# A change to a kernel

A Trainium2 kernel in Tile for eight cores. Each change is traced through the code before it is run; then its result is given, and at the end why.

## The inputs

The reference program's inputs, by name, type and shape, before any split over the cores:

~~~text
L0_attn_x: bfloat16 [4, 1024, 128]
L0_attn_ln_g: bfloat16 [128]
L0_attn_ln_b: bfloat16 [128]
L0_attn_Wq: bfloat16 [128, 128]
L0_attn_bq: bfloat16 [128]
L0_attn_Wk: bfloat16 [128, 128]
L0_attn_bk: bfloat16 [128]
L0_attn_Wv: bfloat16 [128, 128]
L0_attn_bv: bfloat16 [128]
L0_ffn_g_shared: bfloat16 [128]
L0_ffn_W1_s: bfloat16 [2, 128, 512]
L0_ffn_b1_s: bfloat16 [2, 512]
L0_ffn_W2_s: bfloat16 [2, 512, 128]
L0_ffn_b2_s: bfloat16 [2, 128]
L0_ffn_g_routed: bfloat16 [128]
L0_ffn_W1_r: bfloat16 [8, 128, 512]
L0_ffn_b1_r: bfloat16 [8, 512]
L0_ffn_W2_r: bfloat16 [8, 512, 128]
L0_ffn_b2_r: bfloat16 [8, 128]
L0_ffn_centroids: bfloat16 [128, 8]
~~~

## The kernel

This version passes the check below.

~~~python
import concourse.bass as bass
from concourse import mybir
from concourse.masks import make_identity
F32 = mybir.dt.float32
FR = mybir.dt.float32r
BF16 = mybir.dt.bfloat16
I32 = mybir.dt.int32
U32 = mybir.dt.uint32
ALU = mybir.AluOpType
AF = mybir.ActivationFunctionType
AX = mybir.AxisListType
G = 4
WARM = 10
EG = 6
SCALE = 1.0 / (8.0 ** 0.5)
L_LO, L_HI = 2.0 ** -60, 2.0 ** 100
EPS = 1e-5
RMS_EPS = 1.1920928955078125e-07
E_CONST = 2.718281828459045
def input_shard_spec():
    return {"L0_attn_x": (("core_a", "core_b"), None, None)}
def flat(ap):
    return ap.rearrange("p a b -> p (a b)")
def kernel(tc, ins, outs):
    nc = tc.nc
    with (
        tc.sbuf_pool(name="const", bufs=1) as cp,
        tc.sbuf_pool(name="work", bufs=1) as wp,
        tc.psum_pool(name="ps", bufs=1) as pp,
    ):
        with tc.manual_schedule():
            _body(tc, nc, ins, outs[0], cp, wp, pp)
def _body(tc, nc, ins, out, cp, wp, pp):
    x = ins["L0_attn_x"][0]
    pid = nc.partition_id()
    half = pid & 1
    DV, PO, AC, PE = nc.vector, nc.gpsimd, nc.scalar, nc.tensor
    x_sb = cp.tile([128, 8, 128], BF16, name="x_sb")
    xo_sb = cp.tile([128, 4, 128], BF16, name="xo_sb")
    wq_raw = cp.tile([128, 128], BF16, name="wq_raw")
    wk_raw = cp.tile([128, 128], BF16, name="wk_raw")
    wv = cp.tile([128, 128], BF16, name="wv")
    brow_raw = cp.tile([1, 2, 128], BF16, name="brow_raw")
    colb = cp.tile([128, 4], BF16, name="colb")
    g0b = cp.tile([128, 2], BF16, name="g0b")
    bv_bc = cp.tile([128, 128], BF16, name="bv_bc")
    w1 = cp.tile([128, 10, 512], BF16, name="w1")
    w1z = cp.tile([128, 10, 512], BF16, name="w1z")
    w1p = cp.tile([128, 10, 512], BF16, name="w1p")
    w2 = cp.tile([128, 10, 4, 128], BF16, name="w2")
    b2 = cp.tile([10, 128], BF16, name="b2")
    cent_b = cp.tile([128, 8], BF16, name="cent_b")
    xr = x.rearrange("(t p) d -> p t d", p=128)
    nc.sync.dma_start(out=x_sb[:, 0:4, :], in_=xr[:, 0:4, :])
    nc.scalar.dma_start(out=x_sb[:, 4:8, :], in_=xr[:, 4:8, :])
    AC.preload_act_table_set("natural_log_exp_and_others")
    sy = nc.sync.dma_start
    sy(out=wk_raw[:], in_=ins["L0_attn_Wk"][:, :])
    sy(out=wq_raw[:], in_=ins["L0_attn_Wq"][:, :])
    sy(out=colb[:, 0:1], in_=ins["L0_attn_ln_g"][:, None])
    sy(out=colb[:, 1:2], in_=ins["L0_attn_ln_b"][:, None])
    sy(out=brow_raw[:, 0, :], in_=ins["L0_attn_bq"][None, :])
    sy(out=brow_raw[:, 1, :], in_=ins["L0_attn_bk"][None, :])
    sy(out=wv[:], in_=ins["L0_attn_Wv"][:, :])
    sy(out=bv_bc[:], in_=ins["L0_attn_bv"][None, :].broadcast_to([128, 128]))
    sy(out=colb[:, 2:3], in_=ins["L0_ffn_g_shared"][:, None])
    sy(out=colb[:, 3:4], in_=ins["L0_ffn_g_routed"][:, None])
    sy(out=g0b[:, 0:1], in_=ins["L0_ffn_g_shared"][None, 0:1].broadcast_to([128, 1]))
    sy(out=g0b[:, 1:2], in_=ins["L0_ffn_g_routed"][None, 0:1].broadcast_to([128, 1]))
    for nm, lo, hi in (("s", 0, 2), ("r", 2, 10)):
        a = ins["L0_ffn_W1_" + nm]
        sy(out=w1[:, lo:hi, :], in_=a.rearrange("e c h -> c e h"))
        sy(out=w1z[:, lo:hi, :], in_=a.rearrange("e c h -> c e h")[0:1, :, :].broadcast_to([128, hi - lo, 512]))
    sy(
        out=xo_sb[:],
        in_=x[bass.ds(half * 512, 512), :].rearrange("(t p) d -> p t d", p=128),
    )
    sy(out=w2[:, 0:2, :, :], in_=ins["L0_ffn_W2_s"].rearrange("e (a p) c -> p e a c", p=128))
    sy(out=w2[:, 2:10, :, :], in_=ins["L0_ffn_W2_r"].rearrange("e (a p) c -> p e a c", p=128))
    sy(out=b2[0:8, :], in_=ins["L0_ffn_b2_r"][:, :])
    sy(out=b2[8:10, :], in_=ins["L0_ffn_b2_s"][:, :])
    sy(out=cent_b[:], in_=ins["L0_ffn_centroids"][:, :])
    idb = cp.tile([128, 128], BF16, name="idb")
    idf = cp.tile([128, 128], F32, name="idf")
    idr = cp.tile([128, 128], FR, name="idr")
    wqp = cp.tile([128, 16, 32], FR, name="wqp")
    wkp = cp.tile([128, 16, 32], FR, name="wkp")
    wvr = cp.tile([128, 128], FR, name="wvr")
    brow = cp.tile([1, 2, 16, 32], BF16, name="brow")
    ones = cp.tile([1, 2], BF16, name="ones")
    col = cp.tile([128, 4], F32, name="col")
    g0f = cp.tile([128, 2], F32, name="g0f")
    qkb = cp.tile([128, 2, 4], F32, name="qkb")
    vaug = cp.tile([128, 8, 16, 32], BF16, name="vaug")
    lall = cp.tile([128, 2, 4, 2, 4], F32, name="lall")
    iota8 = cp.tile([128, 2, 8], F32, name="iota8")
    iota8i = cp.tile([128, 2, 8], I32, name="iota8i")
    expc = cp.tile([128, 16], F32, name="expc")
    mhalf = cp.tile([128, 2], F32, name="mhalf")
    ones2 = cp.tile([128, 2], F32, name="ones2")
    qp = cp.tile([128, G, 512], FR, name="qp")
    kp = cp.tile([128, G, 1024], FR, name="kp")
    xnT = cp.tile([128, 1024], FR, name="xnT")
    y_tok = cp.tile([128, 4, 128], F32, name="y_tok")
    flag = cp.tile([1, 1], I32, name="flag")
    warm = cp.tile([128, 512], BF16, name="warm")
    DV.memset(warm[:], 0.0)
    DV.memset(ones[:], 1.0)
    DV.memset(brow[:], 0.0)
    DV.memset(brow[:, 1, :, 8:9], 1.0)
    make_identity(nc, idb[:])
    PO.memset(wkp[:].bitcast(F32), 0.0)
    PO.memset(wqp[:].bitcast(F32), 0.0)
    make_identity(nc, idf[:])
    PO.memset(vaug[:, :, :, 9:32], 0.0)
    PO.memset(vaug[:, :, :, 8:9], 1.0)
    PO.memset(expc[:], E_CONST)
    PO.memset(ones2[:], 1.0)
    PO.memset(mhalf[:], -0.5)
    PO.iota(iota8i[:], pattern=[[0, 2], [1, 8]], base=0, channel_multiplier=0)
    PO.tensor_copy(iota8[:], iota8i[:])
    z = wp.tile([128, 8, 128], FR, name="z")
    st1 = wp.tile([128, 8, 6], F32, name="st1")
    mv1 = wp.tile([128, 8, 2], F32, name="mv1")
    r1 = wp.tile([128, 8], F32, name="r1")
    nmr = wp.tile([128, 8], F32, name="nmr")
    def stats1(hh):
        sl = slice(4 * hh, 4 * hh + 4)
        for t in range(4 * hh, 4 * hh + 4):
            DV.bn_stats(st1[:, t, :], x_sb[:, t, :])
        for t in range(4 * hh, 4 * hh + 4):
            DV.bn_aggr(mv1[:, t, :], st1[:, t, :])
        DV.tensor_scalar(r1[:, sl], mv1[:, sl, 1], 1.0 + EPS, EPS * EPS, ALU.mult, ALU.add)
    def rstd1(hh):
        sl = slice(4 * hh, 4 * hh + 4)
        AC.activation(r1[:, sl], r1[:, sl], AF.Ln)
        AC.activation(r1[:, sl], r1[:, sl], AF.Exp, scale=-0.5)
    def z_act(t):
        AC.activation(z[:, t, :], x_sb[:, t, :], AF.Identity, scale=r1[:, t : t + 1], bias=nmr[:, t : t + 1])
    stats1(0)
    rstd1(0)
    for t in range(4, 8):
        DV.bn_stats(st1[:, t, :], x_sb[:, t, :])
    DV.scalar_tensor_tensor(nmr[:, 0:4], mv1[:, 0:4, 0], -1.0, r1[:, 0:4], ALU.mult, ALU.mult)
    z_act(0)
    for t in range(4, 8):
        DV.bn_aggr(mv1[:, t, :], st1[:, t, :])
    DV.tensor_scalar(r1[:, 4:8], mv1[:, 4:8, 1], 1.0 + EPS, EPS * EPS, ALU.mult, ALU.add)
    z_act(1)
    rstd1(1)
    z_act(2)
    DV.tensor_copy(idr[:], idb[:])
    DV.tensor_copy(wkp[:, :, 0:8], wk_raw[:].rearrange("p (h d) -> p h d", d=8))
    DV.tensor_copy(col[:, 0:2], colb[:, 0:2])
    for t in (3, 4, 5, 6, 7):
        DV.tensor_scalar(z[:, t, :], x_sb[:, t, :], mv1[:, t, 0:1], r1[:, t : t + 1], ALU.subtract, ALU.mult)
    for i in (1, 0):
        DV.tensor_copy(brow[:, i, :, 0:8], brow_raw[:, i, :].rearrange("p (h d) -> p h d", d=8))
    DV.tensor_copy(wqp[:, :, 0:8], wq_raw[:].rearrange("p (h d) -> p h d", d=8))
    def stile():
        return pp.tile([128, 2, 512], F32, name="s", tag="s", bufs=3)
    def mtile(dt=F32):
        return pp.tile([128, 512 * 4 // mybir.dt.size(dt)], dt, name="m", tag="m", bufs=1)
    def ytile():
        return pp.tile([128, 512], F32, name="y", tag="y", bufs=1)
    wps = stile()
    for _ in range(WARM):
        PE.matmul(wps[:, 0, :], lhsT=warm[:, 0:128], rhs=warm[:], start=True, stop=True)
    tx = stile()
    for t in range(8):
        PE.matmul(tx[:, t // 4, (t % 4) * 128 : (t % 4) * 128 + 128], lhsT=z[:, t, :], rhs=idr[:], start=True, stop=True)
    bq = mtile()
    for i in range(2):
        for g in range(G):
            c = 2 * (4 * i + g)
            PE.matmul(bq[:, c : c + 2], lhsT=flat(brow[:, i, 4 * g : 4 * g + 4, :]), rhs=ones[:], start=True, stop=True)
    AC.activation(xnT[:, 0:512], tx[:, 0, :], AF.Identity, scale=col[:, 0:1], bias=col[:, 1:2])
    DV.tensor_scalar(xnT[:, 512:1024], tx[:, 1, :], col[:, 0:1], col[:, 1:2], ALU.mult, ALU.add)
    DV.tensor_copy(
        qkb[:].rearrange("p i g -> p (i g)"), bq[:, 0:16].rearrange("p (k two) -> p k two", two=2)[:, :, 0]
    )
    def project(ps, g, i, lo, n, eng):
        wpad = (wqp, wkp)[i]
        dst = (qp, kp)[i][:, g, lo : lo + n]
        rhs = xnT[:, bass.ds(half * 512 + lo, n)] if i == 0 else xnT[:, lo : lo + n]
        PE.matmul(ps, lhsT=flat(wpad[:, 4 * g : 4 * g + 4, :]), rhs=rhs, start=True, stop=True)
        b = qkb[:, i, g : g + 1]
        if eng is AC:
            AC.activation(dst, ps, AF.Identity, bias=b)
        else:
            DV.tensor_scalar(dst, ps, b, None, ALU.add)
    def values(k):
        vp = mtile()
        for u in range(4):
            t = 4 * k + u
            PE.matmul(vp[:, u * 128 : u * 128 + 128], lhsT=xnT[:, t * 128 : t * 128 + 128], rhs=wvr[:], start=True, stop=True)
        for u in range(0, 4, 2):
            t = 4 * k + u
            DV.tensor_tensor(
                vaug[:, t : t + 2, :, 0:8],
                vp[:, u * 128 : u * 128 + 256].rearrange("p (u h d) -> p u h d", u=2, d=8),
                bv_bc[:].rearrange("p (h d) -> p h d", d=8).unsqueeze(1).broadcast_to([128, 2, 16, 8]),
                ALU.add,
            )
    quads = [(hf, g, k) for hf in range(2) for g in range(G) for k in range(4)]
    NQ = len(quads)
    ptile = {}
    yt = {}
    def scores(q):
        hf, g, k = quads[q]
        s = [stile(), stile()]
        for u in range(2):
            kt = 2 * k + u
            for j in range(4):
                PE.matmul(
                    s[j // 2][:, j % 2, u * 256 : u * 256 + 256],
                    lhsT=kp[32 * j : 32 * j + 32, g, kt * 128 : kt * 128 + 128],
                    rhs=qp[32 * j : 32 * j + 32, g, hf * 256 : hf * 256 + 256],
                    start=True,
                    stop=True,
                    tile_position=(32 * j, 0),
                )
        p = wp.tile([128, 4, 512], BF16, name="p", tag="p", bufs=4)
        for c in range(2):
            AC.activation(p[:, 2 * c : 2 * c + 2, :], s[c][:], AF.Exp, scale=SCALE)
        ptile[q] = p
    def av(q):
        hf, g, k = quads[q]
        if k == 0:
            yt[hf, g] = ytile()
        for u in range(2):
            kt = 2 * k + u
            for j in range(4):
                PE.matmul(
                    yt[hf, g][32 * j : 32 * j + 32, 0:256],
                    lhsT=vaug[:, kt, 4 * g + j, :],
                    rhs=ptile[q][:, j, u * 256 : u * 256 + 256],
                    start=(kt == 0),
                    stop=(kt == 7),
                    tile_position=(0, 32 * j),
                )
        if k == 3:
            finish_a(hf, g)
    def finish_a(hf, g):
        yT = wp.tile([128, 256], F32, name="yT", tag="yT", bufs=2)
        DV.tensor_copy(yT[:], yt[hf, g][:, 0:256])
        yt[hf, g] = yT
    def finish_b(hf, g):
        yT = yt[hf, g]
        tp = mtile()
        for t in range(2):
            PE.transpose(tp[:, t * 128 : t * 128 + 128], yT[:, t * 128 : t * 128 + 128], idf[:])
        tv = tp[:, 0:256].rearrange("p (t j r) -> p t j r", t=2, r=32)
        lv = lall[:, hf, g, :, :]
        rc = wp.tile([128, 2, 4], F32, name="rc", tag="rc", bufs=2)
        DV.reciprocal(rc[:], tv[:, :, :, 8])
        dst = y_tok[:, 2 * hf : 2 * hf + 2, 32 * g : 32 * g + 32]
        DV.tensor_tensor(
            dst.rearrange("p t (j d) -> p t j d", d=8),
            tv[:, :, :, 0:8],
            rc[:].unsqueeze(3).broadcast_to([128, 2, 4, 8]),
            ALU.mult,
        )
        DV.tensor_copy(lv, tv[:, :, :, 8])
        DV.tensor_tensor(dst, dst, xo_sb[:, 2 * hf : 2 * hf + 2, 32 * g : 32 * g + 32], ALU.add)
    vd = {}
    def verdict_a():
        lf = lall[:].rearrange("p a b c d -> p (a b c d)")
        m = wp.tile([128, 64], F32, name="gm")
        mn = wp.tile([128, 1], F32, name="gmn")
        DV.tensor_single_scalar(m[:], lf, L_LO, ALU.is_ge)
        DV.scalar_tensor_tensor(m[:], lf, L_HI, m[:], ALU.is_le, ALU.mult)
        DV.tensor_reduce(mn[:], m[:], AX.X, ALU.min)
        vd[0] = mn
    def verdict_b():
        mn = vd[0]
        tot = mtile()
        PE.matmul(tot[0:1, 0:2], lhsT=mn[:], rhs=ones2[:], start=True, stop=True)
        vd[0] = tot
    def verdict_c():
        tot = vd[0]
        DV.tensor_single_scalar(flag[:], tot[0:1, 0:1], 127.5, ALU.is_ge)
    g0w = [False]
    def fold(e):
        k = 0 if e < 2 else 1
        if not g0w[0]:
            g0w[0] = True
            DV.tensor_copy(col[:, 2:4], colb[:, 2:4])
            DV.tensor_copy(g0f[:], g0b[:])
        PO.tensor_scalar(w1z[:, e, :], w1z[:, e, :], g0f[:, k : k + 1], None, ALU.mult)
        DV.scalar_tensor_tensor(
            w1p[:, e, :], w1[:, e, :], col[:, 2 + k : 3 + k], w1z[:, e, :], ALU.mult, ALU.subtract
        )
        if e == 9:
            sy(out=w1p[0:1, 0:2, :], in_=ins["L0_ffn_b1_s"][None, :, :])
            sy(out=w1p[0:1, 2:10, :], in_=ins["L0_ffn_b1_r"][None, :, :])
    def row_max():
        mx = wp.tile([128, 4, 16], F32, name="mx")
        for t in range(4):
            for h in range(16):
                g, j = h // 4, h % 4
                s = stile()
                for c in range(2):
                    PE.matmul(
                        s[:, c, :],
                        lhsT=qp[32 * j : 32 * j + 32, g, t * 128 : t * 128 + 128],
                        rhs=kp[32 * j : 32 * j + 32, g, c * 512 : c * 512 + 512],
                        start=True, stop=True, tile_position=(32 * j, 0),
                    )
                DV.tensor_reduce(mx[:, t, h : h + 1], s[:, 0:2, :], AX.XY, ALU.max, negate=True)
        aug = wp.tile([128, 4, 16, 32], F32, name="aug")
        DV.memset(aug[:], 0.0)
        DV.tensor_copy(aug[:, :, :, 8], mx[:])
        for t in range(4):
            for g in range(G):
                a = mtile()
                PE.transpose(a[:, 0:128], flat(aug[:, t, 4 * g : 4 * g + 4, :]), idf[:])
                d = qp[:, g, t * 128 : t * 128 + 128]
                DV.tensor_tensor(d, d, a[:, 0:128], ALU.add)
    mv2 = wp.tile([128, 4, 2], F32, name="mv2")
    rr = wp.tile([128, 2, 2, 2], F32, name="rr")
    rrv = wp.tile([128, 2, 2, 2], F32, name="rrv")
    un = wp.tile([128, 4, 128], F32, name="un")
    uhT = wp.tile([128, 512], BF16, name="uhT")
    ulT = wp.tile([128, 512], BF16, name="ulT")
    u1T = wp.tile([128, 512], BF16, name="u1T")
    gt = wp.tile([128, 4, 8], F32, name="gt")
    gT = wp.tile([10, 512], BF16, name="gT")
    acc = wp.tile([128, 4, 128], F32, name="acc")
    ob = wp.tile([128, 4, 128], BF16, name="ob")
    hA = wp.tile([128, 10, 4, 256], BF16, name="hA")
    def ln2(hf):
        st = wp.tile([128, 2, 6], F32, name="st2", tag="st2", bufs=2)
        for t in range(2):
            DV.bn_stats(st[:, t, :], y_tok[:, 2 * hf + t, :])
        for t in range(2):
            DV.bn_aggr(mv2[:, 2 * hf + t, :], st[:, t, :])
        var = mv2[:, 2 * hf : 2 * hf + 2, 1]
        DV.tensor_scalar(rrv[:, hf, 1, :], var, 1.0 + RMS_EPS, RMS_EPS * EPS, ALU.mult, ALU.add)
        DV.tensor_scalar(rrv[:, hf, 0, :], var, EPS, None, ALU.add)
        PO.tensor_tensor(rr[:, hf, 1, :], rrv[:, hf, 1, :], mhalf[:], ALU.pow)
        PO.tensor_tensor(rr[:, hf, 0, :], rrv[:, hf, 0, :], mhalf[:], ALU.pow)
    def ln2_b(hf):
        for t in range(2):
            tt = 2 * hf + t
            DV.tensor_scalar(
                un[:, tt, :], y_tok[:, tt, :], mv2[:, tt, 0:1], rr[:, hf, 1, t : t + 1], ALU.subtract, ALU.mult
            )
    def u_transpose(hf):
        up = mtile()
        for t in range(2):
            PE.transpose(up[:, t * 128 : t * 128 + 128], un[:, 2 * hf + t, :], idf[:])
        hs = slice(256 * hf, 256 * hf + 256)
        DV.tensor_copy(uhT[:, hs], up[:, 0:256])
        DV.tensor_copy(u1T[:, hs], uhT[:, hs])
        DV.memset(u1T[0:1, hs], 1.0)
        DV.tensor_tensor(ulT[:, hs], up[:, 0:256], uhT[:, hs], ALU.subtract)
    rt = {}
    rtile = {}
    def router1(hf):
        lgt = mtile()
        lg = lgt[:, 0:16].rearrange("p (t e) -> p t e", e=8)
        for t in range(2):
            ts = slice((2 * hf + t) * 128, (2 * hf + t) * 128 + 128)
            PE.matmul(lg[:, t, :], lhsT=uhT[:, ts], rhs=cent_b[:], start=True, stop=False)
            PE.matmul(lg[:, t, :], lhsT=ulT[:, ts], rhs=cent_b[:], start=False, stop=True)
        def w(name, shape, dt=F32):
            if (name, hf) not in rtile:
                rtile[name, hf] = cp.tile(shape, dt, name=f"{name}{hf}")
            return rtile[name, hf]
        r2i = w("r2i", [128, 2])
        DV.reciprocal(r2i[:], rr[:, hf, 1, :])
        DV.scalar_tensor_tensor(r2i[:], r2i[:], -1.0, rr[:, hf, 0, :], ALU.mult, ALU.mult)
        sc = w("sc", [128, 2, 8])
        DV.tensor_tensor(sc[:], lg, r2i[:].unsqueeze(2).broadcast_to([128, 2, 8]), ALU.mult)
        PO.tensor_tensor(sc[:], expc[:].rearrange("p (t e) -> p t e", e=8), sc[:], ALU.pow)
        rt[hf] = (w, sc)
    def router2(hf):
        w, sc = rt[hf]
        DV.tensor_scalar(sc[:], sc[:], 1.0, None, ALU.add)
        DV.reciprocal(sc[:], sc[:])
        ssum = w("ssum", [128, 2])
        DV.tensor_reduce(ssum[:], sc[:], AX.X, ALU.add)
        DV.reciprocal(ssum[:], ssum[:])
        m8 = w("m8", [128, 2, 8])
        i8 = w("i8", [128, 2, 8], U32)
        for t in range(2):
            DV.max(m8[:, t, :], sc[:, t, :])
        for t in range(2):
            DV.max_index(i8[:, t, :], m8[:, t, :], sc[:, t, :])
        i2 = w("i2", [128, 2, 2])
        DV.tensor_copy(i2[:], i8[:, :, 0:2])
        ma = w("ma", [128, 2, 8])
        mb = w("mb", [128, 2, 8])
        DV.tensor_tensor(ma[:], iota8[:], i2[:, :, 0:1].broadcast_to([128, 2, 8]), ALU.is_equal)
        DV.tensor_tensor(mb[:], iota8[:], i2[:, :, 1:2].broadcast_to([128, 2, 8]), ALU.is_equal)
        DV.tensor_tensor(ma[:], ma[:], mb[:], ALU.add)
        gth = gt[:, 2 * hf : 2 * hf + 2, :]
        DV.tensor_tensor(sc[:], sc[:], ssum[:].unsqueeze(2).broadcast_to([128, 2, 8]), ALU.mult)
        DV.tensor_tensor(gth, sc[:], ma[:], ALU.mult)
        gb = w("gb", [128, 2, 10], BF16)
        DV.memset(gb[:], 1.0)
        DV.tensor_copy(gb[:, :, 0:8], gth)
        rt[hf] = gb
    def router3(hf):
        gb = rt[hf]
        gp = mtile(BF16)
        for t in range(2):
            PE.transpose(gp[0:10, t * 128 : t * 128 + 128], gb[:, t, :], idb[:])
        DV.tensor_copy(gT[:, 256 * hf : 256 * hf + 256], gp[0:10, 0:256])
    def residual(hf):
        for t in range(2 * hf, 2 * hf + 2):
            PO.tensor_scalar(
                acc[:, t, :], y_tok[:, t, :], mv2[:, t, 0:1], rr[:, hf, 0, t - 2 * hf : t - 2 * hf + 1],
                ALU.subtract, ALU.mult,
            )
        tt = slice(2 * hf, 2 * hf + 2)
        PO.tensor_tensor(acc[:, tt, :], acc[:, tt, :], y_tok[:, tt, :], ALU.add)
    def up_a(e, a):
        hp = mtile()
        for u in range(2):
            PE.matmul(
                hp[:, u * 256 : u * 256 + 256], lhsT=w1p[:, e, (a + u) * 128 : (a + u) * 128 + 128], rhs=u1T[:, 0:256],
                start=True, stop=True,
            )
        DV.tensor_copy(hA[:, e, a : a + 2, :], hp[:].rearrange("p (u t) -> p u t", u=2))
    oflip = [0]
    def otile():
        oflip[0] ^= 1
        return mtile() if oflip[0] else ytile()
    def shared_mm(ov, h, t):
        for e in (0, 1):
            for a in range(4):
                PE.matmul(ov, lhsT=h(e, a), rhs=w2[:, e, a, :], start=(e == 0 and a == 0), stop=False)
        PE.matmul(ov, lhsT=gT[:, t * 128 : t * 128 + 128], rhs=b2[:], start=False, stop=True)
    def routed_mm(ov, h, e):
        for a in range(4):
            PE.matmul(ov, lhsT=h(e, a), rhs=w2[:, e, a, :], start=(a == 0), stop=(a == 3))
    def combine(ov, e, t):
        dst = ob if e == 9 else acc
        DV.scalar_tensor_tensor(dst[:, t, :], ov, gt[:, t, e - 2 : e - 1], acc[:, t, :], ALU.mult, ALU.add)
    pj, pq = stile(), stile()
    project(pj[:, 0, 0:256], 0, 1, 0, 256, DV)
    project(pq[:, 0, 0:256], 0, 0, 0, 256, AC)
    project(pj[:, 1, 0:256], 0, 1, 256, 256, DV)
    DV.tensor_copy(wvr[:], wv[:])
    hTA = [cp.tile([128, 4, 256], BF16, name=f"hTA{e}") for e in range(10)]
    def gelu_a(e):
        AC.activation(hTA[e][:], hA[:, e, :, :], AF.Gelu)
    def down_a(e):
        o = otile()
        for t in range(2):
            ov = o[:, t * 128 : t * 128 + 128]
            def h(ee, a, t=t):
                return hTA[ee][:, a, t * 128 : t * 128 + 128]
            if e == 1:
                shared_mm(ov, h, t)
            else:
                routed_mm(ov, h, e)
        if e == 1:
            DV.tensor_tensor(acc[:, 0:2, :], acc[:, 0:2, :], o[:, 0:256].rearrange("p (t c) -> p t c", c=128), ALU.add)
        else:
            for t in range(2):
                combine(o[:, t * 128 : t * 128 + 128], e, t)
    def front(first):
        early, late = {}, {}
        def at(d, i, f):
            d.setdefault(i, []).append(f)
        def proj(g, i, lo, n):
            return lambda: project(mtile()[:, 0:n], g, i, lo, n, DV)
        if first:
            at(late, 0, proj(0, 1, 512, 512))
            at(early, 1, proj(1, 0, 0, 256))
            at(late, 1, lambda: values(0))
            at(late, 2, lambda: values(1))
            at(late, 3, proj(1, 1, 0, 512))
            at(late, 4, proj(1, 1, 512, 512))
            at(late, 5, proj(2, 0, 0, 256))
            at(late, 7, proj(2, 1, 0, 512))
            at(late, 8, proj(2, 1, 512, 512))
            at(late, 9, proj(3, 0, 0, 256))
            at(late, 11, proj(3, 1, 0, 512))
            at(late, 12, proj(3, 1, 512, 512))
            for q, g in ((10, 0), (13, 1), (15, 2), (16, 3)):
                at(late, q, proj(g, 0, 256, 256))
            for e, q in enumerate((2, 3, 4, 5, 7, 8, 9, 11, 12, 13)):
                at(late, q, lambda e=e: fold(e))
        for g in range(G):
            if g < 3:
                at(late, 4 * g + 6, lambda g=g: finish_b(0, g))
                at(late, 16 + 4 * g + 6, lambda g=g: finish_b(1, g))
        at(early, 18, lambda: (finish_b(0, 3), ln2(0), ln2_b(0)))
        at(early, 19, lambda: u_transpose(0))
        at(late, 19, lambda: residual(0))
        at(early, 20, lambda: router1(0))
        at(early, 23, lambda: router2(0))
        at(early, 25, lambda: router3(0))
        ups = [(e, a) for e in range(EG) for a in (0, 2)]
        for n, (e, a) in enumerate(ups):
            at(late, 20 + n, lambda e=e, a=a: up_a(e, a))
        for q in range(NQ):
            scores(q)
            for f in early.get(q, ()):
                f()
            if q >= 2:
                av(q - 2)
            for f in late.get(q, ()):
                f()
        av(NQ - 2)
        av(NQ - 1)
        for e in range(5):
            gelu_a(e)
        finish_b(1, 3)
        verdict_a()
        verdict_b()
        ln2(1)
        verdict_c()
    front(True)
    ok = nc.values_load(flag[0:1, 0:1], min_val=0, max_val=1)
    with tc.If(ok == 0, preferred_fallthrough_block=False):
        row_max()
        front(False)
    ev = [cp.tile([128, 8, n * 128], BF16, name=f"ev{k}") for k, n in enumerate((2, 1, 1))]
    jobs = [(t, (e, e + 1)) for t in (2, 3) for e in range(0, 10, 2)]
    hpB, hB = {}, {}
    def up_b(n):
        t, es = jobs[n]
        hpB[n] = stile()
        for c, e in enumerate(es):
            for a in range(4):
                PE.matmul(
                    hpB[n][:, c, a * 128 : a * 128 + 128],
                    lhsT=w1p[:, e, a * 128 : a * 128 + 128],
                    rhs=u1T[:, t * 128 : t * 128 + 128],
                    start=True, stop=True,
                )
    def gelu_b(n):
        t, es = jobs[n]
        hs = wp.tile([128, 2, 512], BF16, name="hTB", tag="hTB", bufs=4)
        if n == len(jobs) - 1:
            for c in range(2):
                AC.activation(hs[:, c, :], hpB[n][:, c, :], AF.Gelu)
        else:
            AC.activation(hs[:], hpB[n][:], AF.Gelu)
        for c, e in enumerate(es):
            hB[t, e] = hs[:, c, :]
    def down_b(n):
        t, es = jobs[n]
        o = otile()
        def h(e, a):
            return hB[t, e][:, a * 128 : a * 128 + 128]
        if es[0] == 0:
            ov = o[:, 0:128]
            shared_mm(ov, h, t)
            DV.tensor_tensor(acc[:, t, :], acc[:, t, :], ov, ALU.add)
            return
        for c, e in enumerate(es):
            routed_mm(o[:, c * 128 : c * 128 + 128], h, e)
        for c, e in enumerate(es):
            combine(o[:, c * 128 : c * 128 + 128], e, t)
    with tc.collective(replica_groups=[list(range(8))], shared_outs=[v[:] for v in ev], sems=3) as cc:
        def send(k, tiles):
            src = ob[:, tiles[0] : tiles[-1] + 1, :].rearrange("p t c -> p (t c)")
            cc.remote_dma_broadcast_einops(ev[k][:], src, remote_sem=cc.sems[k], repeat="R p f -> S p R f")
        def direct(e):
            hp = stile()
            for a in range(4):
                PE.matmul(
                    hp[:, a // 2, (a % 2) * 256 : (a % 2) * 256 + 256],
                    lhsT=w1p[:, e, a * 128 : a * 128 + 128], rhs=u1T[:, 0:256], start=True, stop=True,
                )
            AC.activation(hTA[e][:].rearrange("p a t -> p (a t)"), hp[:].rearrange("p b c -> p (b c)"), AF.Gelu)
        gelu_a(5)
        direct(6)
        ln2_b(1)
        u_transpose(1)
        direct(7)
        down_a(1)
        router1(1)
        down_a(2)
        direct(8)
        down_a(3)
        router2(1)
        direct(9)
        down_a(4)
        down_a(5)
        up_b(0)
        down_a(6)
        router3(1)
        residual(1)
        up_b(1)
        down_a(7)
        up_b(2)
        down_a(8)
        down_a(9)
        send(0, (0, 1))
        for n in range(len(jobs)):
            gelu_b(n)
            if n + 3 < len(jobs):
                up_b(n + 3)
            down_b(n)
            if n == 4:
                send(1, (2,))
        send(2, (3,))
        for k in range(3):
            cc.wait_inc(cc.sems[k], 16, acquire=[ev[k][:]])
    ov = out[:, :, :].flatten().rearrange("(r t p d) -> p r t d", t=4, p=128, d=128)
    for k, n, t in ((0, 0, 0), (0, 1, 1), (1, 0, 2), (2, 0, 3)):
        eng = (nc.sync, nc.scalar)[t % 2]
        eng.dma_start(out=ov[:, :, t, :], in_=ev[k][:, :, n * 128 : n * 128 + 128])
~~~

## The check

Each version is built for the chip and then run in the instruction-level simulator with its race detector on. The run must end, and the outputs must be finite and agree with the reference within bounds. A version can fail by a data race, a semaphore race, a deadlock, NaN or inf, wrong values, a read of memory that it has not written, or a refusal by the build. The simulator fills memory that was never written with NaN and refuses most reads of bytes that still belong to an earlier tile. Tile gives a tile its slot at its first write; tiles of one tag take their slots in the order in which the code first writes them, while other ready work may be reordered; a deadlock over slots is found when the kernel is built. The race detector takes semaphore waits and drains, with what follows from them, as order. Queue order serves between TensorE's matmuls and transposes, except in the row-tile case below; on another engine it does not order a compute instruction's write after an earlier compute instruction's read, whatever the distance. It also counts as data races, when nothing orders them, two engines on one PSUM bank and 32-partition quadrant, reads included; two matmuls from different row tiles of one tiling mode into one bank and quadrant; and two Pool instructions in which different Q7 cores both read or both write the same 16 partitions, the cores being counted from each operand's start partition. A wait on an engine's compute instruction covers its earlier compute instructions. Most reads of SBUF or PSUM bytes last written under another tensor's name are refused, padding included.

## Change 1, to the kernel above

~~~diff
--- before.py
+++ after.py
@@ -12,6 +12,7 @@
 G = 4
 WARM = 10
 EG = 6
+FILL = (512, 256, 0)
 SCALE = 1.0 / (8.0 ** 0.5)
 L_LO, L_HI = 2.0 ** -60, 2.0 ** 100
 EPS = 1e-5
@@ -68,9 +69,10 @@
     sy(out=g0b[:, 0:1], in_=ins["L0_ffn_g_shared"][None, 0:1].broadcast_to([128, 1]))
     sy(out=g0b[:, 1:2], in_=ins["L0_ffn_g_routed"][None, 0:1].broadcast_to([128, 1]))
     for nm, lo, hi in (("s", 0, 2), ("r", 2, 10)):
-        a = ins["L0_ffn_W1_" + nm]
-        sy(out=w1[:, lo:hi, :], in_=a.rearrange("e c h -> c e h"))
-        sy(out=w1z[:, lo:hi, :], in_=a.rearrange("e c h -> c e h")[0:1, :, :].broadcast_to([128, hi - lo, 512]))
+        a = ins["L0_ffn_W1_" + nm].rearrange("e c h -> c e h")
+        sy(out=w1[1:128, lo:hi, :], in_=a[1:128, :, :])
+        sy(out=w1[0:1, lo:hi, :], in_=ins["L0_ffn_b1_" + nm][None, :, :])
+        sy(out=w1z[1:128, lo:hi, :], in_=a[0:1, :, :].broadcast_to([127, hi - lo, 512]))
     sy(
         out=xo_sb[:],
         in_=x[bass.ds(half * 512, 512), :].rearrange("(t p) d -> p t d", p=128),
@@ -115,6 +117,7 @@
     PO.memset(vaug[:, :, :, 9:32], 0.0)
     PO.memset(vaug[:, :, :, 8:9], 1.0)
     PO.memset(expc[:], E_CONST)
+    PO.memset(w1z[0:1, :, :], 0.0)
     PO.memset(ones2[:], 1.0)
     PO.memset(mhalf[:], -0.5)
     PO.iota(iota8i[:], pattern=[[0, 2], [1, 8]], base=0, channel_multiplier=0)
@@ -206,9 +209,11 @@
     NQ = len(quads)
     ptile = {}
     yt = {}
-    def scores(q):
+    def scores(q, fill=0):
         hf, g, k = quads[q]
         s = [stile(), stile()]
+        if fill:
+            PE.matmul(s[0][:, 0, 0:fill], lhsT=warm[:, 0:128], rhs=warm[:, 0:fill], start=True, stop=True)
         for u in range(2):
             kt = 2 * k + u
             for j in range(4):
@@ -285,38 +290,87 @@
         k = 0 if e < 2 else 1
         if not g0w[0]:
             g0w[0] = True
-            DV.tensor_copy(col[:, 2:4], colb[:, 2:4])
-            DV.tensor_copy(g0f[:], g0b[:])
+            PO.tensor_copy(col[:, 2:4], colb[:, 2:4])
+            PO.memset(col[0:1, 2:4], 1.0)
+            PO.tensor_copy(g0f[:], g0b[:])
         PO.tensor_scalar(w1z[:, e, :], w1z[:, e, :], g0f[:, k : k + 1], None, ALU.mult)
+    def fold_b(e):
+        k = 0 if e < 2 else 1
         DV.scalar_tensor_tensor(
             w1p[:, e, :], w1[:, e, :], col[:, 2 + k : 3 + k], w1z[:, e, :], ALU.mult, ALU.subtract
         )
-        if e == 9:
-            sy(out=w1p[0:1, 0:2, :], in_=ins["L0_ffn_b1_s"][None, :, :])
-            sy(out=w1p[0:1, 2:10, :], in_=ins["L0_ffn_b1_r"][None, :, :])
-    def row_max():
-        mx = wp.tile([128, 4, 16], F32, name="mx")
-        for t in range(4):
-            for h in range(16):
-                g, j = h // 4, h % 4
-                s = stile()
-                for c in range(2):
-                    PE.matmul(
-                        s[:, c, :],
-                        lhsT=qp[32 * j : 32 * j + 32, g, t * 128 : t * 128 + 128],
-                        rhs=kp[32 * j : 32 * j + 32, g, c * 512 : c * 512 + 512],
-                        start=True, stop=True, tile_position=(32 * j, 0),
-                    )
-                DV.tensor_reduce(mx[:, t, h : h + 1], s[:, 0:2, :], AX.XY, ALU.max, negate=True)
-        aug = wp.tile([128, 4, 16, 32], F32, name="aug")
+    def shifted_attention():
+        qf, kf = (a[:].rearrange("p g n -> p (g n)") for a in (qp, kp))
+        vf = vaug[:].rearrange("p t h r -> p (t h r)")
+        aug = cp.tile([128, 4, 32], F32, name="aug")
+        ysum = cp.tile([128, 256], F32, name="ysum")
+        kst = cp.tile([128, 1024], FR, name="kst")
+        qst = cp.tile([128, 256], FR, name="qst")
+        vst = cp.tile([128, 2, 128], BF16, name="vst")
         DV.memset(aug[:], 0.0)
-        DV.tensor_copy(aug[:, :, :, 8], mx[:])
-        for t in range(4):
-            for g in range(G):
+        with tc.For_i(0, 4, 1) as g:
+            with tc.For_i(0, 4, 1) as t:
+                qs = bass.ds(g * 512 + t * 128, 128)
+                DV.tensor_copy(kst[:], kf[:, bass.ds(g * 1024, 1024)])
+                DV.tensor_copy(qst[:, 0:128], qf[:, qs])
+                for j in range(4):
+                    s = stile()
+                    for c in range(2):
+                        PE.matmul(
+                            s[:, c, :],
+                            lhsT=qst[32 * j : 32 * j + 32, 0:128],
+                            rhs=kst[32 * j : 32 * j + 32, c * 512 : c * 512 + 512],
+                            start=True, stop=True, tile_position=(32 * j, 0),
+                        )
+                    DV.tensor_reduce(aug[:, j, 8:9], s[:], AX.XY, ALU.max, negate=True)
                 a = mtile()
-                PE.transpose(a[:, 0:128], flat(aug[:, t, 4 * g : 4 * g + 4, :]), idf[:])
-                d = qp[:, g, t * 128 : t * 128 + 128]
-                DV.tensor_tensor(d, d, a[:, 0:128], ALU.add)
+                PE.transpose(a[:, 0:128], flat(aug[:]), idf[:])
+                DV.tensor_tensor(qf[:, qs], qf[:, qs], a[:, 0:128], ALU.add)
+        with tc.For_i(0, 2, 1) as hf:
+            with tc.For_i(0, 4, 1) as g:
+                DV.memset(ysum[:], 0.0)
+                with tc.For_i(0, 4, 1) as k:
+                    s = [stile(), stile()]
+                    p = wp.tile([128, 4, 512], BF16, name="p", tag="p", bufs=4)
+                    y = ytile()
+                    DV.tensor_copy(kst[:, 0:256], kf[:, bass.ds(g * 1024 + k * 256, 256)])
+                    DV.tensor_copy(qst[:], qf[:, bass.ds(g * 512 + hf * 256, 256)])
+                    for u in range(2):
+                        DV.tensor_copy(vst[:, u, :], vf[:, bass.ds(k * 1024 + u * 512 + g * 128, 128)])
+                    for u in range(2):
+                        for j in range(4):
+                            PE.matmul(
+                                s[j // 2][:, j % 2, u * 256 : u * 256 + 256],
+                                lhsT=kst[32 * j : 32 * j + 32, u * 128 : u * 128 + 128],
+                                rhs=qst[32 * j : 32 * j + 32, :],
+                                start=True, stop=True, tile_position=(32 * j, 0),
+                            )
+                    for c in range(2):
+                        AC.activation(p[:, 2 * c : 2 * c + 2, :], s[c][:], AF.Exp, scale=SCALE)
+                    for u in range(2):
+                        for j in range(4):
+                            PE.matmul(
+                                y[32 * j : 32 * j + 32, 0:256],
+                                lhsT=vst[:, u, j * 32 : j * 32 + 32],
+                                rhs=p[:, j, u * 256 : u * 256 + 256],
+                                start=(u == 0), stop=(u == 1), tile_position=(0, 32 * j),
+                            )
+                    DV.tensor_tensor(ysum[:], ysum[:], y[:, 0:256], ALU.add)
+                tp = mtile()
+                for t in range(2):
+                    PE.transpose(tp[:, t * 128 : t * 128 + 128], ysum[:, t * 128 : t * 128 + 128], idf[:])
+                tv = tp[:, 0:256].rearrange("p (t j r) -> p t j r", t=2, r=32)
+                rc = wp.tile([128, 2, 4], F32, name="rc", tag="rc", bufs=2)
+                DV.reciprocal(rc[:], tv[:, :, :, 8])
+                yn = wp.tile([128, 2, 32], F32, name="yn")
+                DV.tensor_tensor(
+                    yn[:].rearrange("p t (j d) -> p t j d", d=8),
+                    tv[:, :, :, 0:8],
+                    rc[:].unsqueeze(3).broadcast_to([128, 2, 4, 8]),
+                    ALU.mult,
+                )
+                at2 = (slice(None), bass.ds(hf * 2, 2), bass.ds(g * 32, 32))
+                DV.tensor_tensor(y_tok[at2], yn[:], xo_sb[at2], ALU.add)
     mv2 = wp.tile([128, 4, 2], F32, name="mv2")
     rr = wp.tile([128, 2, 2, 2], F32, name="rr")
     rrv = wp.tile([128, 2, 2, 2], F32, name="rrv")
@@ -462,13 +516,13 @@
         else:
             for t in range(2):
                 combine(o[:, t * 128 : t * 128 + 128], e, t)
-    def front(first):
+    def front():
         early, late = {}, {}
         def at(d, i, f):
             d.setdefault(i, []).append(f)
         def proj(g, i, lo, n):
             return lambda: project(mtile()[:, 0:n], g, i, lo, n, DV)
-        if first:
+        if True:
             at(late, 0, proj(0, 1, 512, 512))
             at(early, 1, proj(1, 0, 0, 256))
             at(late, 1, lambda: values(0))
@@ -483,8 +537,9 @@
             at(late, 12, proj(3, 1, 512, 512))
             for q, g in ((10, 0), (13, 1), (15, 2), (16, 3)):
                 at(late, q, proj(g, 0, 256, 256))
-            for e, q in enumerate((2, 3, 4, 5, 7, 8, 9, 11, 12, 13)):
-                at(late, q, lambda e=e: fold(e))
+            for e, q in enumerate((6, 7, 8, 9, 11, 12, 13, 14, 15, 16)):
+                at(early, q - 2, lambda e=e: fold(e))
+                at(late, q, lambda e=e: fold_b(e))
         for g in range(G):
             if g < 3:
                 at(late, 4 * g + 6, lambda g=g: finish_b(0, g))
@@ -499,27 +554,57 @@
         for n, (e, a) in enumerate(ups):
             at(late, 20 + n, lambda e=e, a=a: up_a(e, a))
         for q in range(NQ):
-            scores(q)
-            for f in early.get(q, ()):
-                f()
+            busy = sum(q in d for d in (early, late))
+            scores(q, FILL[min(busy, 2)] if q else 0)
+            for fn in early.get(q, ()):
+                fn()
             if q >= 2:
                 av(q - 2)
-            for f in late.get(q, ()):
-                f()
+            for fn in late.get(q, ()):
+                fn()
+        direct_mm(6)
         av(NQ - 2)
+        direct_mm(7)
         av(NQ - 1)
-        for e in range(5):
+        for e in range(6):
             gelu_a(e)
         finish_b(1, 3)
+        direct_mm(8)
         verdict_a()
         verdict_b()
         ln2(1)
         verdict_c()
-    front(True)
+    hpA = {}
+    def direct_mm(e):
+        if e not in hpA:
+            hpA[e] = stile()
+        for a in range(4):
+            PE.matmul(
+                hpA[e][:, a // 2, (a % 2) * 256 : (a % 2) * 256 + 256],
+                lhsT=w1p[:, e, a * 128 : a * 128 + 128], rhs=u1T[:, 0:256], start=True, stop=True,
+            )
+    def direct_gelu(e):
+        AC.activation(
+            hTA[e][:].rearrange("p a t -> p (a t)"), hpA[e][:].rearrange("p b c -> p (b c)"), AF.Gelu
+        )
+    front()
     ok = nc.values_load(flag[0:1, 0:1], min_val=0, max_val=1)
     with tc.If(ok == 0, preferred_fallthrough_block=False):
-        row_max()
-        front(False)
+        shifted_attention()
+        ln2(0)
+        ln2_b(0)
+        u_transpose(0)
+        residual(0)
+        router1(0)
+        router2(0)
+        router3(0)
+        for e in range(EG):
+            for a in (0, 2):
+                up_a(e, a)
+            gelu_a(e)
+        for e in (6, 7, 8):
+            direct_mm(e)
+        ln2(1)
     ev = [cp.tile([128, 8, n * 128], BF16, name=f"ev{k}") for k, n in enumerate((2, 1, 1))]
     jobs = [(t, (e, e + 1)) for t in (2, 3) for e in range(0, 10, 2)]
     hpB, hB = {}, {}
@@ -562,35 +647,26 @@
         def send(k, tiles):
             src = ob[:, tiles[0] : tiles[-1] + 1, :].rearrange("p t c -> p (t c)")
             cc.remote_dma_broadcast_einops(ev[k][:], src, remote_sem=cc.sems[k], repeat="R p f -> S p R f")
-        def direct(e):
-            hp = stile()
-            for a in range(4):
-                PE.matmul(
-                    hp[:, a // 2, (a % 2) * 256 : (a % 2) * 256 + 256],
-                    lhsT=w1p[:, e, a * 128 : a * 128 + 128], rhs=u1T[:, 0:256], start=True, stop=True,
-                )
-            AC.activation(hTA[e][:].rearrange("p a t -> p (a t)"), hp[:].rearrange("p b c -> p (b c)"), AF.Gelu)
-        gelu_a(5)
-        direct(6)
+        for e in (6, 7, 8):
+            direct_gelu(e)
+        down_a(1)
         ln2_b(1)
         u_transpose(1)
-        direct(7)
-        down_a(1)
+        direct_mm(9)
+        direct_gelu(9)
         router1(1)
         down_a(2)
-        direct(8)
+        up_b(0)
         down_a(3)
         router2(1)
-        direct(9)
         down_a(4)
+        up_b(1)
         down_a(5)
-        up_b(0)
-        down_a(6)
         router3(1)
         residual(1)
-        up_b(1)
+        down_a(6)
+        up_b(2)
         down_a(7)
-        up_b(2)
         down_a(8)
         down_a(9)
         send(0, (0, 1))
~~~

### Trace

Step 1. The hunks, in the diff's order.
- `FILL = (512, 256, 0)`: a new constant.
- W1 loads: rows 1 to 127 of `w1` come from W1 and row 0 from b1. `w1z` rows 1 to 127 come from a broadcast of row 0 of W1.
- Pool `memset(w1z[0:1, :, :], 0.0)`.
- `scores(q, fill)`: an extra full-array matmul into `s[0][:, 0, 0:fill]`, tag "s".
- `fold` is split: `col` and `g0f` are now made on Pool, the VectorE half becomes `fold_b`, and the two b1 DMAs into `w1p` are gone.
- `row_max` becomes `shifted_attention`: dynamic loops, tags "s", "m", "y", "p", "rc", and new `cp` tiles.
- `front()` loses its flag. Fold positions move, fill amounts are passed, and `direct_mm(6)`, `(7)`, `(8)` and `gelu_a(5)` move into it.
- `hpA`, `direct_mm` and `direct_gelu`: "s" tiles held from matmul to Gelu in separate calls.
- The If body: `shifted_attention()` plus the second half-front, with `direct_mm` again for 6, 7 and 8.
- The collective section: `direct_gelu` for 6, 7 and 8 first, then a reordered sequence.

Step 2. W1 row 0. Does `w1p[0]` still equal b1? `w1[0:1]` holds b1, `PO.memset(col[0:1, 2:4], 1.0)` makes the scale 1, and `w1z[0:1]` is 0 and stays 0 after the multiply by `g0f`. So `w1p[0] = b1*1 - 0`. This pairs with `DV.memset(u1T[0:1, hs], 1.0)`. For c from 1 to 127, `w1p[c] = W1[c]*g[c] - W1[0]*g[0]`, as before. All 128 partitions of `w1` and `w1z` have a writer: 127 rows plus 1. The removed DMAs carried no explicit wait.

Step 3. Pool neighbours. `PO.tensor_copy(col[:, 2:4], ...)` is followed by `PO.memset(col[0:1, 2:4], 1.0)`. Partition 0 belongs to Q7 core 0 in both, since both operands start at partition 0. Tile also sees the write-after-write on `col`. The operands are SBUF only, so the rule that GpSimd cannot touch PSUM is kept. `mhalf` and `ones2` merely come after the new memset. No fault arises here.

Step 4. Fold timing. `fold(e)` runs early at q-2 and `fold_b(e)` late at q. Trips: e=0 is 4 and 6; e=4 is 9 and 11; e=9 is 14 and 16. The first `up_a` is late at 20, and `direct_mm(6)` comes after the loop at q=31. Every `w1p[:, e]` read there is written first.

Step 5. Fill. For q=0 the fill is 0. For q=6, `early` (fold(2), at 8-2=6) and `late` are both present, so busy=2 and fill=0. An idle trip, q=29, has only `late` (up_a), so busy=1 and fill=256. Does the fill survive into the scores? The j=0 matmuls write columns 0:256 and 256:512 of that same bank with `start=True`, so both halves are overwritten. The fill uses the whole array and the scores one row tile per bank (`s[j // 2][:, j % 2]`), so within one `scores` call two row tiles of one mode do not share a bank. `warm` was written at the start. This closes on the `start=True` writes.

Step 6. Slots of tag "s" at the end of `front`. The tag has `bufs=3`, each tile being 2 x 512 fp32, that is two banks. With "m" and "y" one bank each, all 8 PSUM banks are taken. `scores(31)` takes two slots, freed by its two Exp activations. `direct_mm(6)` takes the third, last read by an Exp of `scores(30)`. `direct_mm(7)` then needs the first Exp of q=31, and `av(31)` follows on the queue. `direct_mm(8)` needs the second Exp of q=31. These waits are all on earlier work, so `front` itself builds without a cycle. Afterwards the three slots hold `hpA[6]`, `hpA[7]` and `hpA[8]`.

Step 7. Who ends the life of those three tiles? Their reader is `direct_gelu(e)`, whose line is `AC.activation(hTA[e]..., hpA[e]..., AF.Gelu)`. The only calls for 6, 7 and 8 are `for e in (6, 7, 8): direct_gelu(e)` inside `tc.collective`, after the If. Within the If they are accessed again: `if e not in hpA` is false, so `direct_mm(e)` writes the same tiles. A release depends on all accessors of a tile, so none of the three can be released before the code past the If.

Step 8. Does the If body ask for a further "s" tile? `shifted_attention` runs first. In its g, t, j loop, j=0 does `s = stile()` and then the first matmul into `s[:, c, :]`. That is a fourth tile of tag "s" with three slots occupied, so its first write must wait for the release of `hpA[6]`. That release waits for `direct_gelu(6)`, which stands after the If. The If is scheduled as one discrete unit, so the Gelu cannot be moved inside it, nor ahead of it, since it reads what `direct_mm(6)` writes inside. The second loop nest asks for two more with `s = [stile(), stile()]`, against the same three holders.

Could the If being skipped at run time save it? No: slots are given while the program is built, whether or not `ok == 0` ever holds, and both blocks are in the program. Could the `hpA` rewrite count as a new tile? No: the dictionary returns the old one. The cycle stands: first write of `s` -> release of `hpA[6]` -> `direct_gelu(6)` -> end of the If -> first write of `s`.

Step 9. Contrast with the text before. There `direct(6)` wrote its tile and read it in one call after the If, and `row_max` met no "s" tile with a reader still to come. The change that matters is the lifetime spanning the branch.

Step 10. The remaining places, briefly. In `shifted_attention`, `kst` and `qst` are written by VectorE before the matmuls read them. `aug` is zeroed, and column 8 is filled for j=0..3. Each of the four j has its own `s`, so row tiles do not share a bank. `y` takes j at its own 32-partition column tile, and u=0 starts while u=1 accumulates. `yn` is added with `xo_sb` into `y_tok`. The algebra is consistent with `finish_b`.

Step 11. After the If, `direct_gelu` for 6 to 8 would free three slots, then `direct_mm(9)` takes one and `direct_gelu(9)` frees it. `up_b(0)`, `up_b(1)` and `up_b(2)` then fill the three before `gelu_b(0)`, and `up_b(n+3)` follows `gelu_b(n)`. This part is balanced. `gelu_a(5)` in `front` follows `up_a(5, 2)`, late at 20+11=31.

Step 12. Weighing. The folded bias, the fill matmuls and the reordered tail close. The fault is over tag "s": three `hpA` tiles stay live across the If, whose body needs a fourth. It does not depend on data or schedule and would be met at the build, before any simulation. The forecast is a deadlock over slots.

Verdict before the run: it deadlocks (chance of passing: 6 in 100).

### Result

The version deadlocked.

~~~text
concourse.bass_interp.DeadlockException: Deadlock detected!
Tile s_1352 (needed by I-1326, BassTileLoopBlock from kernel.py::311) is waiting for a slot of tag 's' (without tag= or offset=, a tile's tag is its name) of pool 'ps' (bufs=3); all of that tag's slots are held by s_1241, s_1254, s_1283.
If the tiles on a line above must be live at the same time, raise bufs= for their tag or give some of them another tag.
Core 0, ins I-1371, BassTileLoopBlock from kernel.py::329 deadlocked waiting for instruction I-1357, InstMatmult from kernel.py::319 to complete in instruction I-1371
Core 0, ins I-1371, BassTileLoopBlock from kernel.py::329 deadlocked waiting for instruction I-1351, InstTensorCopy from kernel.py::315 to complete in instruction I-1371
Core 0, ins I-1371, BassTileLoopBlock from kernel.py::329 deadlocked waiting for instruction I-1370, InstTensorTensor from kernel.py::328 to complete in instruction I-1371
Core 0, ins I-1371, BassTileLoopBlock from kernel.py::329 deadlocked waiting for instruction I-1358, InstMatmult from kernel.py::319 to complete in instruction I-1371
Core 0, ins I-1371, BassTileLoopBlock from kernels/tile_own_95
~~~

## Trying a fix

Steps 6 to 8 found it. `s_1241`, `s_1254` and `s_1283` are `hpA[6]` to `hpA[8]`; `s_1352` is the first nest's `s`, needed by the loop block I-1326. The I-1371 lines, the last one cut, follow from that. The second nest's pair gets the same cure.

~~~diff
--- before.py
+++ after.py
@@ -315,5 +315,5 @@
                 DV.tensor_copy(qst[:, 0:128], qf[:, qs])
                 for j in range(4):
-                    s = stile()
+                    s = hpA[6 + j % 3]
                     for c in range(2):
                         PE.matmul(
@@ -331,5 +331,5 @@
                 DV.memset(ysum[:], 0.0)
                 with tc.For_i(0, 4, 1) as k:
-                    s = [stile(), stile()]
+                    s = [hpA[6], hpA[7]]
                     p = wp.tile([128, 4, 512], BF16, name="p", tag="p", bufs=4)
                     y = ytile()
~~~

Both loop nests score into tiles that already hold the three slots, so the arm needs no fourth, and `direct_mm` rewrites all three before the Gelus. At j=3 `hpA[6]` gets a second row tile, but only after the `tensor_reduce` of j=0 has read it. The other risk is the nested loops and their dynamic slices, which the slot fault kept from ever being run. The loops' tags "m", "y", "p" and "rc" have no holder across the branch, which favours a pass. Chance of passing: 79 in 100.

The patched version passed the check.

The run confirms that the arm builds without a further tile of tag "s" and that the patched version passes, though not run on a chip. It tests both lines together, so neither is proven alone. What is printed does not show whether the check's data take the arm, so the pass need not mean that its loops were run. The patch cures the fault and gives up no part of the change. Another place, untested: run Gelus 6 to 8 at the end of `front` and give the arm's `direct_mm` new tiles, read there too.

## Why change 1 failed

The rule that decides the case is Tile's release rule: a tile keeps its slot until its last access, and an If is scheduled as one unit, so a reader placed after the branch cannot free a slot inside it. Before the change, `direct(e)` wrote and read its tile in one call after the If, so `row_max` found every slot of the tag free or about to be freed by earlier work.

On a chip. The build stops while the instructions are being ordered, so no program exists and nothing reaches a chip.

The trace in hindsight. The forecast was right, by the real cause. Steps 7 and 8 decided it.

Step 5's count for q=6 holds on a recount: e=2 has q=8 in the list, so `fold(2)` comes early at 6. One reason in step 10 is false: "Each of the four j has its own `s`, so row tiles do not share a bank". Four tiles over three slots mean that two of the j must use the same banks, even with every slot free. What keeps two such row tiles apart is the wait for the earlier `tensor_reduce`, not separate banks; in the patched version that is the wait of j=3 for the read of j=0 from `hpA[6]`.

The result settles the doubt in step 8 whether a branch skipped at run time could escape the slot count: it cannot. Step 11's tail is supported by the patched version, which leaves it as it was and passes.

To carry over. When a tile is first written ahead of a Tile If and has an access after it, count that tag's slots inside the branch: every new tile there competes with the ones held across it.
